# A change to a kernel

A Trainium2 kernel in raw Bass. Each change is traced through the code before it is run; then its result is given, and at the end why.

## The inputs

From the reference program:

~~~python
kernel_name = 'mk_hybrid_d1_jaxref_r8_39ab5f'
~~~

The reference program's inputs, by name, type and shape:

~~~text
L0_attn_a_content: float32 [4, 1024, 128]
L0_attn_a_Wq: float32 [128, 128]
L0_attn_a_Wk: float32 [128, 128]
L0_attn_a_Wv: float32 [128, 128]
L0_attn_b_w_qkv: float32 [384, 128]
L0_attn_b_w_out: float32 [128, 128]
L0_attn_b_b_out: float32 [128]
L0_ffn_router_w: float32 [128, 8]
L0_ffn_expert_bias: float32 [8]
L0_ffn_w1: float32 [8, 128, 128]
L0_ffn_w2: float32 [8, 128, 128]
L0_ffn_w3: float32 [8, 128, 128]
L0_ffn_sw1: float32 [128, 128]
L0_ffn_sw2: float32 [128, 128]
L0_ffn_sw3: float32 [128, 128]
~~~

## The kernel

This version passes the check below. Parts that the changes do not touch are left out, as marked.

~~~python
from contextlib import ExitStack
import numpy as np
import concourse.bass as bass
from concourse import mybir
F32 = mybir.dt.float32
BF16 = mybir.dt.bfloat16
ALU = mybir.AluOpType
ACT = mybir.ActivationFunctionType
AX = mybir.AxisListType
P = 128
B = 4
S = 1024
D = 128
HD = 8
NG = 4
GH = 4
GR = GH * HD
NT = S // P
TILES = B * NT
CHUNK = 512
CT = CHUNK // P
CHUNKS = B * S // CHUNK
HALVES = S // CHUNK
E = 8
NE = E + 1
PARTS = 3
PR = 32
MAXROW = PARTS * PR
# ... lines 29 to 31 left out
DMA = 16
class Buffers:
    pass
def allocate(nc, ctx):
    m = Buffers()
    def sb(name, shape, dt=F32):
        return ctx.enter_context(nc.sbuf_tensor(name, shape, dt))
# ... lines 39 to 45 left out
    m.rope = m.attn[:, 0:2 * S].rearrange("p (k s) -> p k s", k=2)
# ... lines 47 to 60 left out
    m.qx = sb("qx", [P, NG, GH, S], BF16)
    m.kx = sb("kx", [P, NG, GH, S], BF16)
# ... lines 63 to 68 left out
    m.ps_two = ctx.enter_context(nc.psum_tensor("ps_two", [P, 2, 2 * CHUNK], F32))
    m.ps_sum = ctx.enter_context(nc.psum_tensor("ps_sum", [P, 2, CHUNK], F32))
    m.qk_parts = nc.dram_tensor("qk_parts", (B, PARTS, 2, P, S), BF16, kind="Internal").ap()
# ... lines 72 to 77 left out
def hold(eng, sem, value, passed):
    eng.wait_ge(sem, value)
    eng.sem_inc(passed, 1)
def over_chunks(eng, body, lead=0, start=0):
    pairs = (CHUNKS - lead - start) // 2
    def run(t, low, high):
        body(t, low, lambda k: low + k >= 0 and high + k < CHUNKS)
    for t in range(-lead, start):
        run(t, t, t)
    with eng.Fori(0, pairs) as i:
        for h in range(2):
            run(i * 2 + (start + h), start + h, start + h + 2 * pairs - 2)
    for t in range(start + 2 * pairs, CHUNKS):
        run(t, t, t)
def moment_semaphores(nc, ctx, tag):
    def sem(name):
        return ctx.enter_context(nc.semaphore(f"{tag}_{name}"))
    s = Buffers()
    s.moments = sem("moments")
    s.stats_done = sem("stats_done")
    s.stats_kept = sem("stats_kept")
    s.shifted = sem("shifted")
    s.rstd_done = sem("rstd_done")
    s.passed_dve = sem("passed_dve")
    s.passed_pool = sem("passed_pool")
    return s
def moments(dve, m, s, chunk, h):
    hold(dve, s.rstd_done, chunk + 1, s.passed_dve)
    for t in range(CT):
        dve.bn_stats(m.stats[:, h, t, :], m.x[:, tile_cols(chunk * CT + t)]).then_inc(s.moments, 1)
    hold(dve, s.moments, chunk * CT + CT, s.passed_dve)
    for t in range(CT):
        dve.bn_aggr(m.mv[:, h, t, :], m.stats[:, h, t, :]).then_inc(s.stats_done, 1)
    hold(dve, s.stats_done, chunk * CT + CT, s.passed_dve)
    dve.tensor_copy(m.mean[:, bass.ds(chunk * CT, CT)], m.mv[:, h, :, 0]).then_inc(s.stats_kept, 1)
def deviations(pool, m, s, chunk, h):
    hold(pool, s.stats_kept, chunk + 1, s.passed_pool)
    pool.tensor_scalar(m.shifted[:, h, :], m.mv[:, h, :, 1], EPS, 0.0, ALU.add, ALU.add).then_inc(s.shifted, 1)
    hold(pool, s.shifted, chunk + 1, s.passed_pool)
    pool.tensor_tensor(m.rstd[:, bass.ds(chunk * CT, CT)], m.shifted[:, h, :], m.expo[:, :],
                       ALU.pow).then_inc(s.rstd_done, 1)
def setup(nc, m, a):
    with ExitStack() as ctx:
        x_loaded = [ctx.enter_context(nc.semaphore(f"x_loaded{b}")) for b in range(B)]
        loaded = ctx.enter_context(nc.semaphore("loaded"))
        cleared = ctx.enter_context(nc.semaphore("cleared"))
        s = moment_semaphores(nc, ctx, "s")
        block = ctx.enter_context(nc.Block())
        loads = [
# ... lines 127 to 130 left out
        @block.sync
        def _(sp):
            for b in range(B):
                sp.dma_start(m.x[:, b * NT * D:(b + 1) * NT * D].rearrange("p (t d) -> p t d", d=D),
                             a["x"][b, :, :].rearrange("(t p) d -> p t d", p=P)).then_inc(x_loaded[b], DMA)
            for out, src in loads:
                sp.dma_start(out, src).then_inc(loaded, DMA)
            sp.wait_ge(loaded, DMA * len(loads))
        @block.gpsimd
        def _(pool):
            pool.memset(m.kx[:, :, :, :].bitcast(F32), 0.0).then_inc(cleared, 1)
            pool.memset(m.ident[:, :], 0.0).then_inc(cleared, 1)
            pool.memset(m.w01[:, :], 0.0).then_inc(cleared, 1)
            pool.memset(m.causal[:, :], 1.0).then_inc(cleared, 1)
            pool.memset(m.expo[:, :], -0.5)
            pool.memset(m.vg[:, :, :, GR:VW], 1.0)
            pool.memset(m.gates[:, :, E:NE], 1.0)
            pool.wait_ge(cleared, 4)
            pool.affine_select(out=m.causal[:, :], in_=m.causal[:, :], compare_op=ALU.is_ge, fill=0.0,
                               base=0, pattern=[[1, P]], channel_multiplier=-1)
            pool.affine_select(out=m.ident[:, :], in_=m.ident[:, :], compare_op=ALU.not_equal, fill=1.0,
                               base=0, pattern=[[-1, P]], channel_multiplier=1)
            pool.memset(m.w01[:, HD:HD + 1], 1.0)
# ... lines 154 to 165 stand in the diff
def norm_semaphores(nc, ctx, tag):
    def sem(name):
        return ctx.enter_context(nc.semaphore(f"{tag}_{name}"))
# ... lines 169 to 189 left out
LOADS = 2 * PARTS + 1
def load_group(sp, m, b, g, group_loaded):
    for p in range(PARTS):
        rows = slice(p * PR, p * PR + PARTS * HD)
        for c, (dst, first_part, parts) in enumerate(((m.qx, p, 1), (m.kx, 0, PARTS))):
            src = m.qk_parts[bass.ds(b, 1), first_part:first_part + parts, c, g * GR:(g + 1) * GR, :]
            src = src.rearrange("b c (d h) s -> (b c) d (h s)", h=GH)
            sp.dma_start(dst[rows, g, :, :].rearrange("p h s -> p (h s)"),
                         src.to_broadcast([PARTS, HD, GH * S])).then_inc(group_loaded[g], DMA)
# ... lines 199 to 211 stand in the diff
        v_copied = sem("v_copied")
        product = sem("product")
        rotated = sem("rotated")
        high = sem("high")
        rest1 = sem("rest1")
# ... lines 217 to 222 stand in the diff
        rest = room[:, 4096:6144].rearrange("p (h n) -> p h n", h=2)
        vbuf = room[:, 6144:7168].rearrange("p (h n) -> p h n", h=2)
        pbuf = room[:, 7168:10240].bitcast(BF16).rearrange("p (h c n) -> p h c n", h=2, c=PARTS)
        USES = 2 if rope else 1
        def source(h):
            return prod[:, h, 0, :] if rope else m.ps_two[:, h, :]
# ... lines 229 to 236 stand in the diff
            def store(b, h):
                chunk = b * 2 + h
                sp.wait_ge(v_copied, chunk + 1)
                tokens = m.v_rows[bass.ds(b, 1), h * CT:(h + 1) * CT, :, :].rearrange("b t p r -> p (b t) r")
                sp.dma_start(tokens, vbuf[:, h, :].rearrange("p (t r) -> p t r", t=CT)).then_inc(stored[h], DMA)
                for c, part_done in enumerate((high, middle, low_done)):
                    sp.wait_ge(part_done, chunk + 1)
                    rows = m.qk_parts[bass.ds(b, 1), c, :, :, h * CHUNK:(h + 1) * CHUNK]
                    sp.dma_start(rows.rearrange("b i p n -> p (b i) n"),
                                 pbuf[:, h, c, :].rearrange("p (i n) -> p i n", i=2)).then_inc(stored[h], DMA)
                sp.wait_ge(stored[h], (b + 1) * (DMA * (PARTS + 1)))
                sp.sem_inc(staging_free, 1)
# ... lines 249 to 263 stand in the diff
                    pool.wait_ge(product, chunk * 2 + 2)
                    pool.tensor_tensor(prod[:, h, 0, :], prod[:, h, 0, :], prod[:, h, 1, :], ALU.add
                                       ).then_inc(rotated, 1)
                if has(0):
                    h = low % 2
                    pool.wait_ge(middle, t + 1)
                    pool.tensor_tensor(pbuf[:, h, 2, :], rest[:, h, :], pbuf[:, h, 1, :], ALU.subtract
                                       ).then_inc(low_done, 1)
            over_chunks(pool, body, lead=2)
        @block.vector
        def _(dve):
# ... lines 275 to 284 stand in the diff
                        dve.wait_ge(qk_done, chunk * 2 + n + 1)
                        half = low + 1 & 1
                        table = m.rope[:, n, half * CHUNK:(half + 1) * CHUNK].unsqueeze(1).to_broadcast([P, 2, CHUNK])
                        dve.tensor_tensor(prod[:, h, n, :].rearrange("p (i n) -> p i n", i=2),
                                          m.ps_two[:, n, :].rearrange("p (i n) -> p i n", i=2), table,
                                          ALU.mult).then_inc(product, 1)
                if has(0):
                    h = low % 2
                    dve.wait_ge(high, t + 1)
                    if low >= 2:
                        dve.wait_ge(low_done, t - 1)
                    dve.tensor_tensor(rest[:, h, :], source(h), pbuf[:, h, 0, :], ALU.subtract).then_inc(rest1, 1)
            over_chunks(dve, body, lead=3, start=2)
        @block.scalar
        def _(act):
            def body(t, low, has):
                if has(3):
# ... lines 302 to 304 left out
                if has(1):
# ... lines 306 to 308 left out
                    act.activation(vbuf[:, h, :], m.ps_sum[:, h, :], ACT.Copy).then_inc(v_copied, 1)
                    if rope:
# ... lines 311 to 314 left out
                if has(0):
# ... lines 316 to 318 left out
            over_chunks(act, body, lead=3)
        @block.tensor
        def _(pe):
            def body(t, low, has):
                if has(1):
# ... lines 324 to 331 stand in the diff
                        if rope and low >= 1:
                            pe.wait_ge(product, t * 2 + n - 1)
                        if not rope and low >= 2:
# ... lines 335 to 341 left out
                    for k in range(CT):
                        last = pe.matmul(m.ps_sum[:, h, k * D:(k + 1) * D], m.xt[:, h, k * P:(k + 1) * P],
                                         m.w_v[:, :], start=True, stop=True, skip_group_check=True)
                    last.then_inc(v_done, 1)
            over_chunks(pe, body, lead=1, start=2)
def attend(nc, m, layer, group_loaded):
    masked_after = layer == "a"
    n_groups = B * NG
    order = list(range(NT - 1, -1, -1))
# ... lines 351 to 357 stand in the diff
        def sb(name, shape, dt=F32):
            return ctx.enter_context(nc.sbuf_tensor(f"{layer}t_{name}", shape, dt))
        two_filled = sem("two_filled")
# ... lines 361 to 366 left out
        pv_done = sem("pv_done")
        o_copied = sem("o_copied")
# ... lines 369 to 374 stand in the diff
        mparts = sb("mparts", [STEPS, PARTS, P], BF16)
        sums = sb("sums", [P, S])
        recip = sb("recip", [P, NT, GH, 1])
        heads = sb("heads", [P, NT, GH, HD])
        pdiag = sb("pdiag", [P, 2, GH, P])
        block = ctx.enter_context(nc.Block())
        def scores_beside(n_left):
            return STEPS if n_left >= 3 else STEPS - NT if n_left == 2 else 0
        def score_step(v):
# ... lines 384 to 401 stand in the diff
        def over_groups(eng, body):
            body(0, 0, n_groups, True)
            with eng.Fori(0, B - 1) as b:
                for g in range(1, NG):
                    body(b, g, NG, False)
                body(b + 1, 0, NG, False)
            for g in range(1, NG):
                body(B - 1, g, NG - g, False)
        @block.sync
        def _(sp):
            def maxima(n, g):
                sp.wait_ge(split, 4 * n + 4)
                for c in range(PARTS):
                    sp.dma_start(m.qx[MAXROW + c:MAXROW + c + 1, g, :, :].rearrange("p h (t q) -> p (h t) q", q=P),
                                 mparts[:, c, :]).then_inc(max_loaded, DMA)
            def body(b, g, n_left, first):
                n = b * NG + g
                if n_left >= 4:
                    if not first:
                        sp.wait_ge(pv_done, STEPS * n)
                    load_group(sp, m, b + (g + 3) // NG, (g + 3) % NG, group_loaded)
                if n_left >= 2:
                    maxima(n + 1, (g + 1) % NG)
            maxima(0, 0)
            over_groups(sp, body)
        @block.gpsimd
        def _(pool):
            def split_max(n, count, first=False):
                hold(pool, two_read, count, passed)
                if not first:
                    hold(pool, max_loaded, DMA * PARTS * n, passed)
# ... lines 433 to 435 left out
                hold(pool, split, 4 * n + 2, passed)
# ... lines 437 to 439 left out
            def body(b, g, n_left, first):
                n = b * NG + g
                for jj, j in enumerate(order):
                    if masked_after:
                        pool.wait_ge(exp_done, (n * STEPS + jj * GH + GH) * 2)
                        if not (first and jj < 2):
                            pool.wait_ge(pv_done, n * STEPS + 4 * (jj - 1))
# ... lines 447 to 457 stand in the diff
                act.wait_ge(pv_done, (n + 1) * STEPS - 2 * (1 - half))
                act.activation(sums[:, half * CHUNK:(half + 1) * CHUNK], m.ps_sum[:, half, :],
                               ACT.Copy).then_inc(o_copied, 1)
            def body(b, g, n_left, first):
                n = b * NG + g
                for jj in range(NT):
                    if not (first and jj < 4):
                        act.wait_ge(pv_done, n * STEPS + 4 * (jj - 3))
                    for hh in range(GH):
                        for half in range(2):
                            act.wait_ge(t_filled, (n * STEPS + jj * GH + hh) * 2 + half + 1)
                            act.activation(m.probs[:, jj % 4, hh, half * CHUNK:(half + 1) * CHUNK],
                                           m.ps_one[:, half, :], ACT.Exp, scale=SCALE).then_inc(exp_done, 1)
                        if not first and (jj, hh) in ((0, 2), (1, 0)):
                            copy_sums(n - 1, jj)
            over_groups(act, body)
            for half in range(2):
                copy_sums(n_groups - 1, half)
        @block.vector
        def _(dve):
            def take_max(parity, hh, i, slot, count):
                dve.wait_ge(two_filled, count + 1)
                dve.tensor_reduce(negmax[:, parity, hh * NT + i:hh * NT + i + 1], m.ps_two[:, slot, :],
                                  AX.X, ALU.max, negate=True).then_inc(two_read, 1)
            def copy_max(slot, count, n, first=False):
                dve.wait_ge(two_filled, count + 1)
                if not first:
                    dve.wait_ge(split, 4 * n)
                dve.tensor_copy(turned_max[:, :], m.ps_two[0:STEPS, slot, 0:P]).then_inc(two_read, 1)
            def finish(n, b, g, slot, count):
                dve.wait_ge(two_filled, count + 1)
                src = m.ps_two[:, slot, :].rearrange("p (t h r) -> p t h r", t=NT, h=GH)
                dve.reciprocal(recip[:, :, :, :], src[:, :, :, HD:HD + 1]).then_inc(o_step, 1)
                dve.wait_ge(o_step, n * 3 + 1)
                dve.tensor_tensor(heads[:, :, :, :], src[:, :, :, 0:HD],
                                  recip[:, :, :, :].to_broadcast([P, NT, GH, HD]), ALU.mult).then_inc(two_read, 1)
                hold(dve, two_read, count + 1, passed_dve)
                dest = m.x if masked_after else m.attn
                cols = dest[:, bass.ds(b * (NT * D), NT * D)]
                cols = cols.rearrange("p (t d) -> p t d", t=NT)[:, :, g * GR:(g + 1) * GR]
                flat = heads[:, :, :, :].rearrange("p t h d -> p t (h d)")
                if masked_after:
# ... lines 500 to 505 stand in the diff
                    count, slot = uses_before(n, n_left, first) + k, (slot_of(g, first) + k) % 2
                    if kind == "score":
                        ahead, hh, i = score_step(v)
# ... lines 509 to 523 stand in the diff
                if not first:
                    pe.wait_ge(two_read, count - 1)
            def score(g, hh, i, slot):
                for half in range(2):
                    last = pe.matmul(m.ps_two[:, slot, half * CHUNK:(half + 1) * CHUNK],
                                     m.qx[0:MAXROW, g, hh, i * P:(i + 1) * P],
                                     m.kx[0:MAXROW, g, hh, half * CHUNK:(half + 1) * CHUNK], start=True, stop=True)
                last.then_inc(two_filled, 1)
            def turn_max(parity, slot, count):
                pe.wait_ge(two_read, count)
                pe.transpose(m.ps_two[0:STEPS, slot, 0:P], negmax[:, parity, :], m.ident[:, :]
                             ).then_inc(two_filled, 1)
            def turn_sums(n, slot, count):
                pe.wait_ge(o_copied, 2 * n + 2)
                slot_free(count)
                for t in range(NT):
# ... lines 540 to 542 left out
            def weigh(n, g, jj, quarter, first):
                j, half = order[jj], quarter // 2
                if jj == 0 and quarter % 2 == 0 and not first:
                    pe.wait_ge(o_copied, 2 * n - 1 + half)
                if quarter == 0:
                    pe.wait_ge(exp_done, (n * STEPS + jj * GH + GH) * 2)
                lo, hi, edge = quarter * QUARTER, (quarter + 1) * QUARTER, (j + 1) * P
                if not masked_after:
                    pieces = [("all", lo, hi)]
                else:
                    pieces = []
                    if min(hi, edge) > lo:
                        pieces.append(("ones", lo, min(hi, edge)))
                    if hi > max(lo, edge):
                        pieces.append(("all", max(lo, edge), hi))
                    if lo <= j * P < hi:
                        pe.wait_ge(masked, n * NT + jj + 1)
                        pieces.append(("diagonal", j * P, edge))
                for k, (kind, q0, q1) in enumerate(pieces):
                    rows = HD if kind == "diagonal" else HD + 1
                    for hh in range(GH):
                        w = m.w01[:, :] if kind == "ones" else m.vg[:, g, j, hh:hh + GH * (rows - 1) + 1:GH]
                        src = pdiag[:, jj % 2, hh, :] if kind == "diagonal" else m.probs[:, jj % 4, hh, q0:q1]
                        last = pe.matmul(m.ps_sum[32 * hh:32 * hh + rows, half, q0 - half * CHUNK:q1 - half * CHUNK],
                                         w, src, start=jj == 0 and quarter % 2 == 0 and k == 0,
                                         stop=jj == NT - 1 and k == len(pieces) - 1, skip_group_check=True)
                last.then_inc(pv_done, 1)
            def body(b, g, n_left, first):
                n = b * NG + g
                todo = uses(n_left, first)
                k = 0
                def exponents(jj, hh, half):
                    u = (n * STEPS + jj * GH + hh) * 2 + half
                    if not (first and jj == 0 and hh == 0):
                        pe.wait_ge(exp_done, u - 1)
                    pe.matmul(m.ps_one[:, half, :], m.kx[:, g, hh, order[jj] * P:(order[jj] + 1) * P],
                              m.qx[:, g, hh, half * CHUNK:(half + 1) * CHUNK], start=True, stop=True
                              ).then_inc(t_filled, 1)
                pe.wait_ge(max_loaded, DMA * PARTS * (n + 1))
                for step in range(STEPS):
                    jj, hh = divmod(step, GH)
                    exponents(jj, hh, 0)
                    while k < len(todo) and todo[k][0] == step:
                        _, kind, v = todo[k]
                        count, slot = uses_before(n, n_left, first) + k, (slot_of(g, first) + k) % 2
                        if kind == "score":
                            ahead, sh, i = score_step(v)
                            sg = (g + ahead) % NG
                            if sh == 0 and i == 0:
                                pe.wait_ge(group_loaded[sg], DMA * LOADS * (b + (g + ahead) // NG + 1))
                            slot_free(count)
                            score(sg, sh, i, slot)
                        elif kind == "sums":
                            turn_sums(n - 1, slot, count)
                        else:
                            turn_max((g + 1) % 2, slot, count)
                        k += 1
                    exponents(jj, hh, 1)
                    if jj:
# ... lines 602 to 615 stand in the diff
            turn_sums(n_groups - 1, uses_in_all % 2, uses_in_all)
def project_out(nc, m):
    with ExitStack() as ctx:
        def sem(name):
            return ctx.enter_context(nc.semaphore(f"o_{name}"))
        s = moment_semaphores(nc, ctx, "o")
# ... lines 622 to 628 left out
        block = ctx.enter_context(nc.Block())
        @block.scalar
        def _(act):
            def body(t, low, has):
                if has(2):
                    if low + 2 >= 2:
                        act.wait_ge(turned, t + 1)
                    act.activation(m.xn[:, low % 2, :], m.attn[:, chunk_cols(t + 2)], ACT.Copy).then_inc(copied, 1)
                if has(1):
                    h = (low + 1) % 2
                    act.wait_ge(turned, t + 2)
                    act.activation(m.xt[:, h, :], m.ps_one[:, h, :], ACT.Copy).then_inc(at_done, 1)
            over_chunks(act, body, lead=2)
        @block.tensor
        def _(pe):
            def body(t, low, has):
                if has(1):
# ... lines 646 to 651 left out
                if has(0):
# ... lines 653 to 660 left out
            over_chunks(pe, body, lead=1, start=2)
        @block.gpsimd
        def _(pool):
            def body(t, low, has):
                x = m.x[:, chunk_cols(t)]
                hold(pool, biased, t + 1, s.passed_pool)
                pool.tensor_tensor(x, x, mix[:, low % 2, :], ALU.add).then_inc(added, 1)
                if low > 0:
                    deviations(pool, m, s, t - 1, 1 - low % 2)
            pool.sem_inc(s.rstd_done, 2)
            over_chunks(pool, body, start=2)
            deviations(pool, m, s, CHUNKS - 1, 1)
        @block.vector
        def _(dve):
            def body(t, low, has):
                if has(2):
                    h = low % 2
                    dve.wait_ge(mixed, t + 3)
                    if low >= 0:
                        dve.wait_ge(added, t + 1)
                    bias = m.b_out[:, :].unsqueeze(1).to_broadcast([P, CT, D])
                    dve.tensor_tensor(mix[:, h, :].rearrange("p (t d) -> p t d", t=CT),
                                      m.ps_two[:, h, 0:CHUNK].rearrange("p (t d) -> p t d", t=CT),
                                      bias, ALU.add).then_inc(biased, 1)
                if has(0):
                    hold(dve, added, t + 1, s.passed_dve)
# ... lines 687 to 698 stand in the diff
        room = m.room[:, B * S:]
        def scratch(n):
            return room[:, n * TILES * E:(n + 1) * TILES * E].rearrange("p (t e) -> p t e", e=E)
        logits, prob, sel, eq, rank, hot, sel2, hot2 = (scratch(n) for n in range(8))
        small = room[:, 8 * TILES * E:8 * TILES * E + 4 * TILES].rearrange("p (k t) -> p k t", k=4)
# ... lines 704 to 712 stand in the diff
        def _(act):
            def body(t, low, has):
                h = low % 2
                act.wait_ge(s.turned, t + 1)
                if low >= 2:
                    act.wait_ge(scored, t - 1)
                act.activation(m.xt[:, h, :], m.ps_one[:, h, :], ACT.Copy).then_inc(s.xt_done, 1)
                act.activation(xt_all[:, chunk_cols(t)], m.ps_one[:, h, :], ACT.Copy).then_inc(kept, 1)
            over_chunks(act, body, start=2)
            act.wait_ge(step, 2)
            act.activation(prob, prob, ACT.Exp).then_inc(exped, 1)
        @block.tensor
        def _(pe):
            def body(t, low, has):
                if has(1):
                    if low + 1 >= 2:
                        pe.wait_ge(kept, t)
                    norm_pe_turn(pe, m, s, t + 1, low + 1)
                if has(0):
                    h = low % 2
                    pe.wait_ge(s.xt_done, t + 1)
                    if low >= 2:
                        pe.wait_ge(taken, t - 1)
                    for k in range(CT):
                        last = pe.matmul(m.ps_sum[:, h, k * E:(k + 1) * E], m.xt[:, h, k * P:(k + 1) * P],
                                         m.w_router[:, :], start=True, stop=True, skip_group_check=True)
                    last.then_inc(scored, 1)
            over_chunks(pe, body, lead=1, start=2)
        @block.vector
# ... lines 742 to 758 stand in the diff
            def chain(ins):
                done[0] += 1
                ins.then_inc(step, 1)
                dve.wait_ge(step, done[0])
            dve.wait_ge(taken, CHUNKS)
# ... lines 764 to 772 left out
            for src, out in ((sel, hot), (sel2, hot2)):
                chain(dve.tensor_reduce(small[:, 2, :], src, AX.X, ALU.max))
                chain(dve.tensor_tensor(eq, src, wide(2), ALU.is_equal))
                chain(dve.tensor_tensor(eq, eq, rank, ALU.mult))
                chain(dve.tensor_reduce(small[:, 3, :], eq, AX.X, ALU.max))
                chain(dve.tensor_tensor(out, rank, wide(3), ALU.is_equal))
                if out is hot:
# ... lines 780 to 786 stand in the diff
            return ctx.enter_context(nc.semaphore(f"{layer}e_{name}"))
        h_done = sem("h_done")
        s_done = sem("s_done")
        a_done = sem("a_done")
        y_done = sem("y_done")
# ... lines 792 to 797 stand in the diff
        acc_free = sem("acc_free")
        room = m.room[:, 2 * B * S:]
        silu = room[:, 0:1024].rearrange("p (k n) -> p k n", k=2)
# ... lines 801 to 803 left out
        block = ctx.enter_context(nc.Block())
        gates_flat = m.gates[:, :, :].rearrange("p t e -> p (t e)")
        @block.tensor
        def _(pe):
            def hidden(b, k):
                h, e = divmod(k, NE)
                x1 = xt_all[:, bass.ds((b * 2 + h) * CHUNK, CHUNK)]
# ... lines 811 to 822 left out
            with pe.Fori(0, B) as b:
# ... lines 824 to 829 left out
        @block.scalar
        def _(act):
            with act.Fori(0, B) as b:
                for k in range(2 * NE):
                    act.wait_ge(h_done, b * (2 * NE) + k + 1)
                    act.activation(silu[:, k % 2, :], m.ps_two[:, k % 2, 0:CHUNK], ACT.Silu).then_inc(s_done, 1)
        @block.vector
        def _(dve):
# ... lines 838 to 844 left out
            def gather(b, k):
# ... lines 846 to 856 left out
                if e == NE - 1:
                    hold(dve, acc_done, before + CT, passed)
                    if not last_layer:
                        dve.tensor_copy(m.x[:, chunk_cols(b * 2 + h)], acc[:, h, :]).then_inc(put, 1)
                        dve.wait_ge(put, b * 2 + h + 1)
                        moments(dve, m, s, b * 2 + h, h)
            with dve.Fori(0, B) as b:
                for k in range(2 * NE):
# ... lines 865 to 868 left out
                                      ALU.mult).then_inc(a_done, 1)
                    if k:
# ... lines 871 to 876 stand in the diff
                over_chunks(pool, lambda t, low, has: deviations(pool, m, s, t, low % 2))
        if last_layer:
            @block.sync
            def _(sp):
                sp.sem_inc(acc_free, 2)
                rows = out.rearrange("b (h t p) d -> p b h t d", p=P, t=CT)
                with sp.Fori(0, B) as b:
                    for h in range(2):
                        sp.wait_ge(acc_done, (b * (2 * NE) + (h + 1) * NE) * CT)
                        sp.dma_start(rows[:, bass.ds(b, 1), h, :, :].rearrange("p b t d -> p (b t) d"),
                                     acc[:, h, :].rearrange("p (t d) -> p t d", t=CT)).then_inc(stored[h], DMA)
                        sp.wait_ge(stored[h], DMA * (b + 1))
                        sp.sem_inc(acc_free, 1)
def build(nc, a, out):
    with ExitStack() as ctx:
        m = allocate(nc, ctx)
        xt_all = m.room[:, 0:B * S]
        group_loaded = {layer: [ctx.enter_context(nc.semaphore(f"{layer}_group_loaded{g}")) for g in range(NG)]
                        for layer in "ab"}
        expert_loads = [
            (m.w_out[:, :], a["b_wout"]), (m.b_out[:, :], a["b_bias"].partition_broadcast(P)),
            (m.w_router[:, :], a["router"]), (m.e_bias[:, :], a["e_bias"].partition_broadcast(P)),
        ]
# ... lines 900 to 918 stand in the diff
    qkv = np.asarray(i["L0_attn_b_w_qkv"]).T
    wq, wk, wv = qkv[:, 0:D], qkv[:, D:2 * D], qkv[:, 2 * D:3 * D]
# ... lines 921 to 930 left out
def _rope_tables():
# ... lines 932 to 936 left out
    rows = np.broadcast_to(rows[:, None, :, None, :], (2, NG, 2 * half, GH, S)).reshape(2, P, S)
    return np.ascontiguousarray(rows.transpose(1, 0, 2)).astype(np.float32)
def kernel(**inputs):
# ... lines 940 to 944 left out
    args = {k[3:]: nc.dram_tensor(k, v.shape, F32, kind="ExternalInput").ap() for k, v in arrays.items()}
    out = nc.dram_tensor("out_dram", (B, S, D), F32, kind="ExternalOutput").ap()
# ... lines 947 to 949 left out
~~~

## The check

Each version is built for the chip and then run in the instruction-level simulator with its race detector on. The run must end, and the outputs must be finite and agree with the reference within bounds. A version can fail by a data race, a semaphore race, a deadlock, NaN or inf, wrong values, a read of memory that it has not written, or a refusal by the build. The simulator fills memory that was never written with NaN and refuses most reads of bytes that still belong to an earlier tile.

## Change 1, to the kernel above

~~~diff
--- before.py
+++ after.py
@@ -154,12 +154,8 @@
             pool.sem_inc(s.rstd_done, 2)
             for chunk in range(CHUNKS):
                 deviations(pool, m, s, chunk, chunk % 2)
-            pool.wait_ge(s.rstd_done, 2 + CHUNKS)
-            pool.memset(m.kx[MAXROW:MAXROW + PARTS, :, :, :], 1.0)
         @block.vector
         def _(dve):
-            dve.memset(m.qx[:, :, :, :].bitcast(F32), 0.0)
-            dve.memset(m.ps_sum[:, :, :], 0.0)
             for chunk in range(CHUNKS):
                 dve.wait_ge(x_loaded[chunk // HALVES], DMA)
                 moments(dve, m, s, chunk, chunk % 2)
@@ -199,13 +195,12 @@
     sp.dma_start(m.vg[:, g, :, 0:GR],
                  m.v_rows[bass.ds(b, 1), :, :, g * GR:(g + 1) * GR].rearrange("b t p r -> p (b t) r")
                  ).then_inc(group_loaded[g], DMA)
-def project(nc, m, layer, weights, later, group_loaded):
+def project(nc, m, layer, later, group_loaded):
     rope = layer == "b"
     with ExitStack() as ctx:
         def sem(name):
             return ctx.enter_context(nc.semaphore(f"{layer}p_{name}"))
         s = norm_semaphores(nc, ctx, f"{layer}p")
-        w_loaded = sem("w_loaded")
         later_loaded = sem("later_loaded")
         qk_done = sem("qk_done")
         v_done = sem("v_done")
@@ -217,6 +212,7 @@
         middle = sem("middle")
         low_done = sem("low_done")
         stored = [sem(f"stored{h}") for h in range(2)]
+        zeroed = sem("zeroed")
         staging_free = sem("staging_free")
         room = m.room
         prod = room[:, 0:4096].rearrange("p (h k n) -> p h k n", h=2, k=2)
@@ -229,8 +225,6 @@
         block = ctx.enter_context(nc.Block())
         @block.sync
         def _(sp):
-            for out, src in weights:
-                sp.dma_start(out, src).then_inc(w_loaded, DMA)
             for out, src in later:
                 sp.dma_start(out, src).then_inc(later_loaded, DMA)
             sp.sem_inc(staging_free, 2)
@@ -249,15 +243,21 @@
             for b in range(2):
                 for h in range(2):
                     store(b, h)
-            for g in range(3):
-                load_group(sp, m, 0, g, group_loaded)
+            if not rope:
+                sp.wait_ge(zeroed, NG + 1)
+            load_group(sp, m, 0, 0, group_loaded)
             with sp.Fori(0, B - 2) as b:
                 for h in range(2):
                     store(b + 2, h)
+            for g in range(1, 3):
+                load_group(sp, m, 0, g, group_loaded)
             if later:
                 sp.wait_ge(later_loaded, DMA * len(later))
         @block.gpsimd
         def _(pool):
+            if not rope:
+                pool.memset(m.kx[MAXROW:MAXROW + PARTS, :, :, :], 1.0).then_inc(zeroed, 1)
+                pool.wait_ge(zeroed, 1)
             def body(t, low, has):
                 if rope and has(2):
                     chunk, h = t + 2, low % 2
@@ -275,10 +275,11 @@
             def body(t, low, has):
                 if has(3):
                     norm_dve_apply(dve, m, s, t + 3, low + 3)
+                if not rope and low == -1:
+                    for g in range(NG):
+                        dve.memset(m.qx[:, g, :, :].bitcast(F32), 0.0).then_inc(zeroed, 1)
                 if rope and has(1):
                     chunk, h = t + 1, (low + 1) % 2
-                    if low + 1 <= 0:
-                        dve.wait_ge(w_loaded, DMA * len(weights))
                     if low + 1 >= 2:
                         dve.wait_ge(rest1, chunk - 1)
                     for n in range(2):
@@ -324,8 +325,6 @@
                     norm_pe_turn(pe, m, s, t + 1, low + 1)
                 if has(0):
                     h = low % 2
-                    if weights and low <= 0:
-                        pe.wait_ge(w_loaded, DMA * len(weights))
                     pe.wait_ge(s.xt_done, t + 1)
                     for n in range(USES):
                         slot = n if rope else h
@@ -351,7 +350,7 @@
     STEPS = NT * GH
     QUARTER = S // 4
     USES = STEPS + 2
-    AHEAD = STEPS + 1 + NT
+    AHEAD = STEPS + 1
     with ExitStack() as ctx:
         def sem(name):
             return ctx.enter_context(nc.semaphore(f"{layer}t_{name}"))
@@ -369,6 +368,7 @@
         o_step = sem("o_step")
         passed = sem("passed")
         passed_dve = sem("passed_dve")
+        mom = moment_semaphores(nc, ctx, f"{layer}tm") if masked_after else None
         negmax = sb("negmax", [P, 2, STEPS])
         turned_max = sb("turned_max", [STEPS, P])
         left = sb("left", [STEPS, P])
@@ -384,18 +384,21 @@
             return (1 + (NT + v) // STEPS, (NT + v) // NT % GH, v % NT)
         def uses(n_left, first):
             out = []
+            v = -NT if first else 0
             for step in range(STEPS):
-                if step < scores_beside(n_left):
-                    out.append((step, "score", step))
+                until = (step + 1) * (STEPS + NT) // STEPS - NT if first else min(step + 1, scores_beside(n_left))
+                while v < until:
+                    out.append((step, "score", v))
+                    v += 1
                 if step == NT and not first:
                     out.append((step, "sums", 0))
-                if step == STEPS - NT + 1 and n_left >= 2:
+                if step == STEPS - NT + (3 if first else 1) and n_left >= 2:
                     out.append((step, "max", 0))
             return out
         def uses_before(n, n_left, first):
             if first:
                 return AHEAD
-            return n * USES + AHEAD - 1 - (NT if n_left == 1 else 0)
+            return n * USES + AHEAD + NT - 1 - (NT if n_left == 1 else 0)
         def slot_of(g, first):
             return uses_before(g if g else NG, NG, first) % 2
         uses_in_all = uses_before(n_groups - 1, 1, False) + 1
@@ -447,11 +450,19 @@
                         pool.tensor_tensor(pdiag[:, jj % 2, :, :], m.probs[:, jj % 4, :, j * P:(j + 1) * P],
                                            m.causal[:, :].unsqueeze(1).to_broadcast([P, GH, P]),
                                            ALU.mult).then_inc(masked, 1)
+                    if masked_after and g == 0 and not first and jj == 4:
+                        for h in range(HALVES):
+                            deviations(pool, m, mom, (b - 1) * HALVES + h, h)
                     if jj == 5 and n_left >= 2:
-                        done = min(STEPS - NT + 2, scores_beside(n_left)) + (0 if first else 1) + 1
+                        done = [kind for _, kind, _ in uses(n_left, first)].index("max") + 1
                         split_max(n + 1, uses_before(n, n_left, first) + done)
+            if masked_after:
+                pool.sem_inc(mom.rstd_done, 2)
             split_max(0, STEPS + 1, first=True)
             over_groups(pool, body)
+            if masked_after:
+                for h in range(HALVES):
+                    deviations(pool, m, mom, (B - 1) * HALVES + h, h)
         @block.scalar
         def _(act):
             def copy_sums(n, half):
@@ -500,6 +511,10 @@
                     dve.tensor_tensor(cols, cols, flat, ALU.add).then_inc(o_step, 2)
                 else:
                     dve.tensor_copy(cols, flat).then_inc(o_step, 2)
+            def sequence_moments(n, b):
+                hold(dve, o_step, n * 3, passed_dve)
+                for h in range(HALVES):
+                    moments(dve, m, mom, b * HALVES + h, h)
             def body(b, g, n_left, first):
                 n = b * NG + g
                 for k, (_, kind, v) in enumerate(uses(n_left, first)):
@@ -509,15 +524,17 @@
                         take_max((g + ahead) % 2, hh, i, slot, count)
                     elif kind == "sums":
                         finish(n - 1, *((b, g - 1) if g else (b - 1, NG - 1)), slot, count)
+                        if masked_after and g == 0:
+                            sequence_moments(n, b - 1)
                     else:
                         copy_max(slot, count, n + 1)
             for v in range(STEPS):
                 take_max(0, v // NT, v % NT, v % 2, v)
             copy_max(0, STEPS, 0, first=True)
-            for i in range(NT):
-                take_max(1, 0, i, (i + 1) % 2, STEPS + 1 + i)
             over_groups(dve, body)
             finish(n_groups - 1, B - 1, NG - 1, uses_in_all % 2, uses_in_all)
+            if masked_after:
+                sequence_moments(n_groups, B - 1)
         @block.tensor
         def _(pe):
             def slot_free(count, first=False):
@@ -602,14 +619,11 @@
                         weigh(n, g, jj - 1, hh, first)
                     elif not first:
                         weigh(n - 1, (g - 1) % NG, NT - 1, hh, False)
-            for v in range(STEPS + NT):
-                if v % STEPS == 0:
-                    pe.wait_ge(group_loaded[v // STEPS], DMA * LOADS)
-                if v == STEPS:
-                    turn_max(0, 0, STEPS)
-                count = v + v // STEPS
-                slot_free(count, first=count < 2)
-                score(v // STEPS, v // NT % GH, v % NT, count % 2)
+            pe.wait_ge(group_loaded[0], DMA * LOADS)
+            for v in range(STEPS):
+                slot_free(v, first=v < 2)
+                score(0, v // NT, v % NT, v % 2)
+            turn_max(0, 0, STEPS)
             over_groups(pe, body)
             for quarter in range(4):
                 weigh(n_groups - 1, NG - 1, NT - 1, quarter, False)
@@ -687,12 +701,10 @@
                     moments(dve, m, s, t, low % 2)
             over_chunks(dve, body, lead=2)
 def route(nc, m, xt_all, layer):
-    with_moments = layer == "a"
     with ExitStack() as ctx:
         def sem(name):
             return ctx.enter_context(nc.semaphore(f"{layer}r_{name}"))
         s = norm_semaphores(nc, ctx, f"{layer}r")
-        mom = moment_semaphores(nc, ctx, f"{layer}r") if with_moments else None
         kept = sem("kept")
         scored, taken = sem("scored"), sem("taken")
         step, exped, ranked = sem("step"), sem("exped"), sem("ranked")
@@ -704,9 +716,6 @@
         block = ctx.enter_context(nc.Block())
         @block.gpsimd
         def _(pool):
-            if with_moments:
-                pool.sem_inc(mom.rstd_done, 2)
-                over_chunks(pool, lambda t, low, has: deviations(pool, m, mom, t, low % 2))
             for e in range(E):
                 pool.memset(rank[:, :, e:e + 1], float(E - e)).then_inc(ranked, 1)
         @block.scalar
@@ -742,17 +751,13 @@
         def _(dve):
             flat = room[:, 0:TILES * E]
             def body(t, low, has):
-                if with_moments and has(4):
-                    moments(dve, m, mom, t + 4, low % 2)
                 if has(2):
-                    if with_moments:
-                        dve.wait_ge(mom.rstd_done, t + 5)
                     norm_dve_apply(dve, m, s, t + 2, low + 2)
                 if has(0):
                     dve.wait_ge(scored, t + 1)
                     dve.tensor_copy(flat[:, bass.ds(t * (CT * E), CT * E)], m.ps_sum[:, low % 2, 0:CT * E]
                                     ).then_inc(taken, 1)
-            over_chunks(dve, body, lead=4)
+            over_chunks(dve, body, lead=2)
             def wide(k):
                 return small[:, k, :].unsqueeze(2).to_broadcast([P, TILES, E])
             done = [0]
@@ -780,7 +785,7 @@
                     chain(dve.scalar_tensor_tensor(sel2, hot, -3.0e38, sel, ALU.mult, ALU.add))
             chain(dve.tensor_tensor(hot, hot, hot2, ALU.add))
             chain(dve.tensor_tensor(m.gates[:, :, 0:E], hot, prob, ALU.mult))
-def experts(nc, m, xt_all, layer, out):
+def experts(nc, m, xt_all, layer, out, loads):
     last_layer = out is not None
     with ExitStack() as ctx:
         def sem(name):
@@ -792,6 +797,7 @@
         acc_done = sem("acc_done")
         begun = sem("begun")
         passed = sem("passed")
+        loaded = sem("loaded")
         put = sem("put")
         s = None if last_layer else moment_semaphores(nc, ctx, f"{layer}e")
         stored = [sem(f"stored{h}") for h in range(2)]
@@ -871,6 +877,11 @@
                         gather(b, k - 1)
                 gather(b, 2 * NE - 1)
         if not last_layer:
+            @block.sync
+            def _(sp):
+                for dst, src in loads:
+                    sp.dma_start(dst, src).then_inc(loaded, DMA)
+                sp.wait_ge(loaded, DMA * len(loads))
             @block.gpsimd
             def _(pool):
                 pool.sem_inc(s.rstd_done, 2)
@@ -900,19 +911,19 @@
         for w, routed, shared in ((m.w1, "w1", "sw1"), (m.w3, "w3", "sw3"), (m.w2, "w2", "sw2")):
             expert_loads += [(w[:, 0:E, :], a[routed].rearrange("e i o -> i e o")), (w[:, E, :], a[shared])]
         setup(nc, m, a)
-        project(nc, m, "a", [], expert_loads, group_loaded["a"])
+        project(nc, m, "a", expert_loads, group_loaded["a"])
         attend(nc, m, "a", group_loaded["a"])
         route(nc, m, xt_all, "a")
-        experts(nc, m, xt_all, "a", None)
-        project(nc, m, "b", [
+        experts(nc, m, xt_all, "a", None, [
             (m.w_q[:, 0, 0, :], a["b_wq"]), (m.w_q[:, 1, 0, :], a["b_wk"]),
             (m.w_q[:, 0, 1, :], a["b_wq_swapped"]), (m.w_q[:, 1, 1, :], a["b_wk_swapped"]),
             (m.w_v[:, :], a["b_wv"]), (m.rope, a["rope"]),
-        ], [], group_loaded["b"])
+        ])
+        project(nc, m, "b", [], group_loaded["b"])
         attend(nc, m, "b", group_loaded["b"])
         project_out(nc, m)
         route(nc, m, xt_all, "b")
-        experts(nc, m, xt_all, "b", out)
+        experts(nc, m, xt_all, "b", out, [])
 def _layout(i):
     perm = np.arange(D).reshape(NG, GH, HD).transpose(0, 2, 1).reshape(-1)
     swap = np.roll(np.arange(D).reshape(NG, GH, HD), HD // 2, axis=2).transpose(0, 2, 1).reshape(-1)
~~~

### Trace

1. The diff, in order.
- `setup`: drops the Pool `memset` of `kx` rows 96..98 with its `rstd_done` wait, and the DVE memsets of `qx` and `ps_sum`.
- `project`: drops `weights` and `w_loaded` and adds semaphore `zeroed`. SP waits `NG + 1`, loads group 0 before the `Fori` and groups 1 and 2 after it. Pool memsets `kx` rows 96..98 (+1) and waits for 1. DVE memsets four `qx` groups (+1 each).
- `attend`: `AHEAD` 41 to 33, new `uses` schedule, max at step 27 in the first body, moments moved in under `mom`.
- `route`: moments removed, lead 4 to 2.
- `experts`: SP loads the layer b weights and the rope table.
- `build`: new call arguments.

2. Does removing the `ps_sum` memset leave unwritten PSUM? `copy_sums` reads `m.ps_sum[:, half, :]` over 128 partitions, while `weigh` writes 9 rows per quadrant. `project` a runs first and writes `m.ps_sum[:, h, k * D:(k + 1) * D]` for k=0..3, which is 512 columns on all 128 partitions, for h=0 and 1. The remaining rows hold finite products. Closed.

3. Who zeroes `qx` before its first read or load? `over_chunks(dve, body, lead=3, start=2)` runs t=-3,-2,-1,0,1 unrolled, then low=2,3 in the loop. `low == -1` is met once, giving four increments. With Pool's one the total is 5. SP's `wait_ge(zeroed, NG + 1)` requires all five before any `load_group`, so rows 96..98 and 99..127 of `qx` are zero before use. The `kx` rows are written once, and loads touch only rows p*32..p*32+23. Layer b keeps the `kx` rows and rows 99..127 of `qx`. The memory itself is ordered.

4. Group loads: group 0 of sequence 0 reads `qk_parts` b=0, and `store(0, h)` waits `stored[h]` before returning. Groups 1 and 2 come after every store. PE in `attend` waits `group_loaded[0]` for 7*16, then `group_loaded[1]` at v=-8, where `score_step(-8)` gives (1,0,0). `group_loaded[2]` is waited at v=24, which gives (2,0,0). Closed.

5. Do the counts of `ps_two` uses agree?
- Before the bodies: 32 scores and one max, 33 = `AHEAD`.
- First body: v from -8 to 31, since `until` at step 31 is 32*40//32-8=32. That is 40 scores plus max, 41.
- `uses_before(1)` = 34+33+8-1 = 74 = 33+41. Steady bodies use 32+2=34. With n_left 2 the count is 24+2=26, and the last body subtracts 8.
- Slots: count 33 is odd and `slot_of` gives 33%2=1. Each n adds an even 34.
Closed.

6. Is the first body's max placed after all of group 1's scores? At step 27 `until` is 28*40//32-8=27, so v up to 26 is out, and group 1 ends at v=23. Scores 24..26 write `negmax` parity 0, which `turn_max(0)` has already read, since DVE's `copy_max` waited on it. Pool's `done` is 27+8+1=36, and 33+36=69 is exactly the count after the DVE copy. Steady: 26 scores, the sums and the max give 28, the old value.

7. Can Pool's split at jj=5 deadlock against PE at step 27? Pool issues `masked` for jj=5 before `split_max`. PE at steps 24..27 weighs jj=5, and `turn_max` at step 27 needs nothing later from Pool. `masked` for jj=6 is first needed at step 28. `copy_max` needs `split` 4, already reached by `split_max(0)`. No cycle.

8. Moments in `attend`: `finish` adds 3 to `o_step`, so after `finish(n-1)` the value is 3n, which `sequence_moments` holds on. For b=0, chunks 0 and 1 need `rstd_done` 1 and 2, given by `sem_inc(2)`. For b=1, chunks 2 and 3 need 3 and 4, given by deviations 0 and 1, which Pool issued in body 4 at jj=4. DVE's sums use sits at step 8 and waits on no later Pool work. The last sequence: chunks 6 and 7 follow `finish(15)` and `o_step` 48, and Pool drains both. `m.x` columns are complete, as group 3 finished. Nobody else reads `mean` or `rstd` in this block. Closed.

9. `experts` a loads `w_q`, `w_v` and `rope` (a view of `attn`), and SP waits for all of them before the block ends. The printed readers of those names in layer a are in `project`, already over. Where `acc` lies is in left-out lines. Removing the `w_loaded` waits closes through that last wait and the block end.

10. Back to `zeroed`. Can its waits be met by differing increments? Pool: `pool.memset(m.kx[MAXROW...], 1.0).then_inc(zeroed, 1)` then `pool.wait_ge(zeroed, 1)`. DVE in the same block: `dve.memset(m.qx[:, g, :, :].bitcast(F32), 0.0).then_inc(zeroed, 1)`, four times. Nothing printed makes DVE wait for Pool before t=-1, since `body` on Pool does nothing at these trips without rope. The value 1 may therefore come from Pool's memset or from DVE's first. The Pool memset covers 4*4*1024=16384 elements per partition, while a DVE group is 2048 words at 0.96 GHz, about 2 µs, so either order is plausible. The SP wait for 5 is unambiguous, but the Pool wait for 1 does not identify its producer.

11. Does anything else order the two? The printed code keeps `passed_dve` and `passed_pool` apart, and semaphores such as `cleared`, `moments` and `two_read` have one incrementing engine each. `zeroed` has two, with a partial wait. No data depends on the Pool wait: the later Pool writes go to `pbuf`. The numbers would stay right, and only the semaphore discipline is broken.

12. Weighing: data flow, counts and slots hold up. The remaining fault is the Pool wait on `zeroed` at 1, which unordered Pool and DVE increments can both meet in `project` a, early in the run. The forecast is a semaphore race there, with some doubt whether the detector objects to a wait that guards no data.

Verdict before the run: it fails with a semaphore race (chance of passing: 36 in 100).

### Result

The version failed with a semaphore race.

~~~text
SemaphoreRace: Pool (I-421) waits for semaphore $136 ap_zeroed >= 1, which can be met by Pool (I-418) (incremented it to 1) and also by DVE (I-456) (incremented it to 2), DVE (I-457) (incremented it to 3), DVE (I-458) (incremented it to 4), DVE (I-459) (incremented it to 5): on hardware the wait may pass after either.
~~~

## Trying a fix

Step 10 already found it: the Pool wait I-421 on $136 `ap_zeroed` >= 1 follows the Pool memset I-418, and the four DVE memsets I-456 to I-459 can meet it too. No data rests on this wait, so the repair drops it and keeps the wait of SP for all `NG + 1` increments.

~~~diff
--- before.py
+++ after.py
@@ -258,5 +258,4 @@
             if not rope:
                 pool.memset(m.kx[MAXROW:MAXROW + PARTS, :, :, :], 1.0).then_inc(zeroed, 1)
-                pool.wait_ge(zeroed, 1)
             def body(t, low, has):
                 if rope and has(2):
~~~

The only remaining wait on `zeroed` is that of SP for 5, which counts one Pool and four DVE increments, so no surplus increment can meet it. SP still passes it before its loads and the block end, hence both memsets finish before `attend`. Later Pool work here writes `pbuf` only. No semaphore or memory is added. The doubt left is a second fault that the stop hid, such as the left-out place of `acc` beside the rope load in `experts`. Chance of passing: 80 in 100.

The patched version failed with a data race.

~~~text
RaceCondition: Serialization hazard (Pool instruction with Q7 core 0 writing SBUF partitions 96-111 then Pool instruction with Q7 core 6 writing SBUF partitions 96-111): the earlier instruction is Pool instruction #32 and engine Pool is only synchronized with Pool instructions through #31 when the current instruction issues; two Q7 cores both reading, or both writing, the same 16 SBUF partitions at the same time can corrupt data and hang the Pool engine (seen on trn2 hardware). Make the Pool engine wait for the earlier instruction's completion before it issues the current one.
Earlier instruction:
I-418 :  PL Memset out=[dt.bfloat16@kx_set+1572864:[[16384, 3], [1, 16384]]] mode=Const constant=16256  update:S[ap_zeroed]++1
Current instruction:
[cut]
~~~

### A second try, on top of the first

The first fault is gone, but the first patch fell short: the wait it dropped guards no data, yet it kept two Q7 cores apart. The memset I-418 starts at partition 96, and the cores are counted from the operand's start partition, so core 0 writes 96-111. A later Pool instruction has core 6 on the same partitions. The message is cut before naming it; likely it is the first printed subtract into `pbuf[:, h, 2, :]`, which spans all 128 partitions. Pool is synchronized only through #31 and the memset is #32. In setup's older form the block's end followed the memset; the change moved it ahead of other Pool work. A repair must make Pool wait for this memset, through a count that DVE cannot meet: a semaphore of its own, `ones`, which SP waits for too.

~~~diff
--- before.py
+++ after.py
@@ -214,4 +214,5 @@
         stored = [sem(f"stored{h}") for h in range(2)]
         zeroed = sem("zeroed")
+        ones = sem("ones")
         staging_free = sem("staging_free")
         room = m.room
@@ -245,5 +246,6 @@
                     store(b, h)
             if not rope:
-                sp.wait_ge(zeroed, NG + 1)
+                sp.wait_ge(zeroed, NG)
+                sp.wait_ge(ones, 1)
             load_group(sp, m, 0, 0, group_loaded)
             with sp.Fori(0, B - 2) as b:
@@ -257,5 +259,6 @@
         def _(pool):
             if not rope:
-                pool.memset(m.kx[MAXROW:MAXROW + PARTS, :, :, :], 1.0).then_inc(zeroed, 1)
+                pool.memset(m.kx[MAXROW:MAXROW + PARTS, :, :, :], 1.0).then_inc(ones, 1)
+                pool.wait_ge(ones, 1)
             def body(t, low, has):
                 if rope and has(2):
~~~

Pool now issues nothing after the memset until `ones` is 1, and only that memset increments it, so the wait has one producer and the core hazard closes. SP needs 4 on `zeroed`, from DVE alone, and 1 on `ones`; together these are the five old increments. Pool waits on its own finished work, so no cycle arises. The cost is one semaphore. A later fault in `attend` or in the loads of `experts` may still be hidden. Chance of passing: 84 in 100.

The patched version passed the check.

The last run confirms that the patched version passes this check; it was not run on a chip. The patch cures both faults. Nothing of the change is given up: SP still waits for the same five increments, now as 4 and 1. In the first try "both memsets" are five instructions, one of Pool and four of DVE. The second try says that a repair "must" use a count that DVE cannot meet. That is too strict: keeping the old Pool wait and ordering the DVE increments after it would also have met both rules. The second cause names the later Pool instruction only as likely.

## Why change 1 failed

Two rules decide the case. The first message reports a breach of the first: increments that a wait does not count, but that can stand in for those it counts, must be ordered after that wait, or after the increments it counted. In `project` for layer a the DVE memsets were ordered after neither.

The second comes from the second message: Pool must wait for its own earlier instruction when two Q7 cores would both read, or both write, the same 16 partitions. The Trainium skill, in its GPSIMD Engine Reference, adds that consecutive Pool instructions are no barrier between the cores. The Pool wait therefore had a purpose, though no data rests on it.

Before the change the `kx` memset was the last Pool instruction of `setup`, after a wait for `2 + CHUNKS` on `rstd_done`, and the block's end followed it. It shared no semaphore with DVE.

On a chip the group loads were ordered after the memsets, since SP waited for all five increments. The hazard of the two cores was not excluded: a DVE increment could let Pool past its wait while its memset still ran.

The trace in hindsight. Step 10 decided it, naming the Pool memset, the four DVE memsets and the wait for 1. Step 11 is right that no data depends on that wait, but goes too far with "only the semaphore discipline is broken": the run without the wait failed with a hazard between two Q7 cores. Its message says that this hazard can corrupt data, so "The numbers would stay right" goes too far as well. In step 3, "The `kx` rows are written once" is false for rows 96..98: the Pool memset of all of `kx` in `setup` writes 0.0 there, and the one in `project` then writes 1.0. The order of the two is safe, since the end of the block of `setup` lies between them. Recounted: 4 + 1 = 5 increments; first-body uses 40 + 1 = 41, and 33 + 41 = 74; the max at 33 + 36 = 69; `o_step` 16 * 3 = 48. The first result settles the doubt in step 12: the checker does object to a wait that guards no data. The patched version changes none of the lines that steps 2 to 9 rest on except those of `zeroed` in step 3, where the memset of Pool and the wait of SP now use `ones` as well. Step 9 leaves the place of `acc` to left-out lines. In step 10, the reading that nothing holds DVE back rested partly on the left-out `norm_dve_apply`, and the first message bears it out.

To carry over. When a change makes a second engine increment an existing or new semaphore, check each wait below the full total: if increments from another engine that the wait does not count can stand in for those it counts, and are ordered neither after the wait nor after the increments that it counts, it is a semaphore race, even where the wait guards no data. Before dropping such a wait, check whether it keeps two Q7 cores off the same partitions; if it does, keep that order, for instance by a wait on a semaphore of its own.
